# A change to a kernel

A Trainium2 kernel in raw Bass. Each change is traced through the code before it is run; then its result is given, and at the end why.

## The inputs

From the reference program:

~~~python
kernel_name = 'mk_conv_attn_hybrid_d2_conv_nchw256_r4_00a84d'
~~~

The reference program's inputs, by name, type and shape:

~~~text
x: float32 [4, 64, 16, 16]
L0_conv_Wg: float32 [32, 64]
L0_conv_bg: float32 [32]
L0_conv_Wt: float32 [32, 64]
L0_conv_bt: float32 [32]
L0_conv_Wp: float32 [32, 64]
L0_conv_bp: float32 [32]
L0_conv_Wo: float32 [64, 32]
L0_conv_bo: float32 [64]
L1_attn_W_attn: float32 [64, 192]
L1_attn_W_proj: float32 [64, 64]
L1_ffn_Wr: float32 [64, 8]
L1_ffn_br: float32 [8]
L1_ffn_W1: float32 [8, 64, 64]
L1_ffn_b1: float32 [8, 64]
L1_ffn_g1: float32 [8, 64]
L1_ffn_be1: float32 [8, 64]
L1_ffn_m1: float32 [8, 64]
L1_ffn_v1: float32 [8, 64]
L1_ffn_W2: float32 [8, 64, 64]
L1_ffn_b2: float32 [8, 64]
L1_ffn_g2: float32 [8, 64]
L1_ffn_be2: float32 [8, 64]
L1_ffn_m2: float32 [8, 64]
L1_ffn_v2: float32 [8, 64]
L1_ffn_Wo: float32 [8, 64, 64]
L1_ffn_bo: float32 [8, 64]
~~~

## The kernel

This version passes the check below. Parts that the changes do not touch are left out, as marked.

~~~python
from contextlib import ExitStack
import numpy as np
import concourse.bass as bass
from concourse import mybir
F32 = mybir.dt.float32
F32R = mybir.dt.float32r
BF16 = mybir.dt.bfloat16
ALU = mybir.AluOpType
ACT = mybir.ActivationFunctionType
X = mybir.AxisListType.X
P = 128
MASKED = -3.0e38
EPS_LN = 1e-5
EPS_BN = 1e-3
SHAPES = dict(B=4, C=64, CI=32, E=8)
ROWS = {"conv": SHAPES["C"] + 1}
ROLE_THETA, ROLE_PHI, ROLE_Q, ROLE_K = range(4)
PACKS = {
    "conv": (("th4", 256), ("vx", 129), ("g", 65), ("woT", 64)),
    "ident": (("ident", 128), ("roles", 4), ("experts", 8)),
    "attn": (("qk", 256), ("v", 64), ("proj", 64), ("causal", 128), ("bn", 40)),
    "ffn": (("w1", 512), ("w2", 512), ("wo", 256), ("wr", 8), ("br", 8), ("bo", 128)),
}
def columns(pack):
    at, start = {}, 0
    for name, n in PACKS[pack]:
        at[name] = slice(start, start + n)
        start += n
    return at, start
def laid_out(inputs):
    w = {n: np.asarray(inputs[n]) for n in inputs}
    C, CI, E = SHAPES["C"], SHAPES["CI"], SHAPES["E"]
# ... lines 33 to 37 left out
    B, N = w["x"].shape[0], w["x"].shape[2] * w["x"].shape[3]
# ... lines 39 to 83 left out
def conv_attention_moe(nc, a):
    B, C, H, W = a["out"].shape
    N = H * W
    CI, E = SHAPES["CI"], SHAPES["E"]
    NB = N // P
    HEADS, HS = 4, C // 4
    PAIRS = E * C // P
    assert (B, C, N, CI, NB, E, PAIRS) == (4, 64, 256, 32, 2, 8, 4)
    SB = 2
    HW = 2 * HS
    CX = 2 * C + 1
    with ExitStack() as ctx:
        def sb(name, shape, dt=F32):
            return ctx.enter_context(nc.sbuf_tensor(name, shape, dt))
        def ps(name, shape):
            return ctx.enter_context(nc.psum_tensor(name, shape, F32))
        def sem(name):
            return ctx.enter_context(nc.semaphore(name))
# ... lines 102 to 122 left out
        ones_r = sb("ones_r", [P, P], F32R)
# ... lines 124 to 134 left out
        def per_batch(name, shape, dt=F32):
            return [sb(f"{name}{b}", shape, dt) for b in range(B)]
        def two(name, shape, dt=F32):
            return [sb(f"{name}{i}", shape, dt) for i in range(2)] * (B // 2)
        x1 = sb("x1", [C + 1, B, N])
        f_tmp = per_batch("f_tmp", [P, 2, N], F32R)
        th_s = per_batch("th_s", [P, N], F32R)
        ph_s = per_batch("ph_s", [P, N], F32R)
        vx = per_batch("vx", [P, NB, CX])
        m1 = per_batch("m1", [P, NB])
        diag1 = per_batch("diag1", [P, NB, P], F32R)
        p1 = per_batch("p1", [P, NB, N])
# ... lines 147 to 149 left out
        ln = [dict(st=per_batch(f"ln{i}_st", [P, NB, 6]), mv=per_batch(f"ln{i}_mv", [P, NB, 2]),
                   var=per_batch(f"ln{i}_var", [P, NB]), rs=per_batch(f"ln{i}_rs", [P, NB]),
                   xs=per_batch(f"ln{i}_xs", [P, NB, 2, C]))
              for i in range(2)]
# ... lines 154 to 175 left out
        cw = sb("cw", [P, N])
        h2 = sb("h2", [P, PAIRS, B * N])
        o_sb = sb("o_sb", [P, B // SB, N])
        A = ps("A", [P, 3, 512])
        PR = [ps(f"PR{i}", [P, 512]) for i in range(2)]
        Q = [ps(f"Q{i}", [P, 512]) for i in range(2)]
        M = ps("M", [P, 512])
        sums = [A[:, 2, 0:N], PR[0][:, 0:N]]
        pv1 = [Q[(b + 1) % 2][:, 0:NB * (C + 1)].rearrange("p (n c) -> p n c", n=NB) for b in range(B)]
        vps = M[:, 0:NB * C]
        pv2 = M[:, N:2 * N]
        uT = M[:, 0:N]
        yTps = M[0:C, N:2 * N]
        x_in = [sem(f"x_in{i}") for i in range(2)]
        conv_in, ident_in, attn_in, ffn_in, out_done = map(
            sem, ("conv_in", "ident_in", "attn_in", "ffn_in", "out_done"))
        warm_ok = sem("warm_ok")
        filled = sem("filled")
        v_const = sem("v_const")
        vx_w, vxw_ok = sem("vx_w"), sem("vxw_ok")
        bn_step, bn_pow, wr_ok, sel_ok = map(sem, ("bn_step", "bn_pow", "wr_ok", "sel_ok"))
        f_ps, vx_ps, f_rnd, f_split, vx_ok = map(sem, ("f_ps", "vx_ps", "f_rnd", "f_split", "vx_ok"))
        s1_ps, m1_ok, d1_ok, s1t_ps, p1_ok, pv1_ps, r1_ok, t1_ok = map(
            sem, ("s1_ps", "m1_ok", "d1_ok", "s1t_ps", "p1_ok", "pv1_ps", "r1_ok", "t1_ok"))
        for i, l in enumerate(ln):
            for n in ("stats", "aggr", "eps", "pow", "xs", "T", "TT"):
                l["s_" + n] = sem(f"ln{i}_s_{n}")
        q_ps, k_ps, v_ps, q_rnd, k_rnd, k_split, q_ok, k_ok, v_ok = map(
            sem, ("q_ps", "k_ps", "v_ps", "q_rnd", "k_rnd", "k_split", "q_ok", "k_ok", "v_ok"))
        s2a_ps, s2b_ps, m2_ok, d2a_ok, d2b_ok, s2t_ps, p2_ok = map(
            sem, ("s2a_ps", "s2b_ps", "m2_ok", "d2a_ok", "d2b_ok", "s2t_ps", "p2_ok"))
        pv2_ps, u_ok, uT_ps, r2_ok, y2_ok, yT_ps, y_ok, pj_ps, t2_ok = map(
            sem, ("pv2_ps", "u_ok", "uT_ps", "r2_ok", "y2_ok", "yT_ps", "y_ok", "pj_ps", "t2_ok"))
        rows_done = sem("rows_done")
        layer_ps, relu_ok, xsum_ok = map(sem, ("layer_ps", "relu_ok", "xsum_ok"))
        g_ps, g_step, g_exp, g_ok, gT_ps, gT_ok, wb_ps, cw_ps, cw_ok = map(
            sem, ("g_ps", "g_step", "g_exp", "g_ok", "gT_ps", "gT_ok", "wb_ps", "cw_ps", "cw_ok"))
        gated, l3_ps, o_ok = map(sem, ("gated", "l3_ps", "o_ok"))
        STEPS, LAG = 13, 2
        FILL = {"loads": 10, 1: 4, 4: 4, "router": 2}
        def schedule(even, odd):
            for slot in range(STEPS + LAG * (B - 1)):
                for step in (even, odd)[slot % 2]:
                    b = (slot - int(step)) // LAG
                    if 0 <= b < B:
                        yield step, b
        def diagonal(engine, out, m):
            n = m.shape[1]
            return engine.tensor_tensor(out, neg_ident[:, :].unsqueeze(1).to_broadcast([P, n, P]),
                                        m.unsqueeze(2).to_broadcast([P, n, P]), ALU.mult)
        def own_columns(v2_b, start):
            return v2_b[:, :, :, start:start + HS]
        SETS = [(0, 1), (2,), (3,)]
        SET_ENDS = {batches[-1]: s for s, batches in enumerate(SETS[:-1])}
        LAYERS = 2 * PAIRS
        def layer(s, i, q):
            n = LAYERS * s + PAIRS * i + q
            return n, (Q if s == len(SETS) - 1 else PR)[n % 2][:, 0:len(SETS[s]) * N]
        def columns_of(s):
            return slice(SETS[s][0] * N, (SETS[s][-1] + 1) * N)
        block = ctx.enter_context(nc.Block())
        @block.sync
        def _(sp):
            sp.dma_start(x1[:, 0, :], a["x1"][:, 0, :]).then_inc(x_in[0], 16)
            sp.dma_start(x1[:, 1:B, :], a["x1"][:, 1:B, :]).then_inc(x_in[1], 16)
            sp.dma_start(packs["attn"][:, :], a["pack_attn"]).then_inc(attn_in, 16)
            sp.dma_start(packs["ffn"][:, :], a["pack_ffn"]).then_inc(ffn_in, 16)
            ov = a["out"].rearrange("(s t) c h w -> s (t c) (h w)", t=SB)
            for s in range(B // SB):
                sp.wait_ge(o_ok, s + 1)
                sp.dma_start(ov[s], o_sb[:, s, :]).then_inc(out_done, 16)
            sp.wait_ge(out_done, 16 * (B // SB))
        @block.gpsimd
        def _(pool):
            pool.memset(ones_f[:, :], 1.0).then_inc(filled, 1)
            pool.memset(half[:, :], -0.5).then_inc(filled, 1)
            for i in range(2):
                pool.memset(own_columns(v2[i], HS), 1.0).then_inc(filled, 1)
            def root(i, b):
                pool.wait_ge(ln[i]["s_eps"], b + 1)
                pool.tensor_tensor(ln[i]["rs"][b][:, :], ln[i]["var"][b][:, :], half[:, 0:NB],
                                   ALU.pow).then_inc(ln[i]["s_pow"], 1)
            for step, b in schedule(even=(10, 6), odd=(9, 7, 3, 1)):
                if step == 1:
                    if b == 0:
                        pool.wait_ge(v_const, 2)
                        pool.wait_ge(filled, 2)
                    pool.wait_ge(m1_ok, b + 1)
                    diagonal(pool, diag1[b][:, :, :], m1[b][:, :]).then_inc(d1_ok, 1)
                if step == 3:
                    root(0, b)
                if step == 7 and b == 0:
                    pool.wait_ge(bn_step, 1)
                    pool.tensor_tensor(bn_rs[:, :, :].rearrange("p a q -> p (a q)"),
# ... lines 270 to 278 left out
                if step == 10 and 0 < b < B - 1:
                    pool.wait_ge(ln[1]["s_TT"], b + 1)
                    if b > 1:
                        pool.wait_ge(xsum_ok, b - 1)
# ... lines 283 to 286 left out
        def _(act):
            act.dma_start(packs["conv"][:, :], a["pack_conv"]).then_inc(conv_in, 16)
            act.dma_start(packs["ident"][:, :], a["pack_ident"]).then_inc(ident_in, 16)
            def copy(out, in_):
                return act.activation(out, in_, ACT.Copy)
            act.wait_ge(vx_w, 1)
            copy(conv_vx[:, 0:C], Q[1][0:C + 1, 0:C]).then_inc(vxw_ok, 1)
            def relu(s, i, q):
                n, bank = layer(s, i, q)
                out = (h2 if i else h1)[:, q, columns_of(s)]
                act.wait_ge(layer_ps, n + 1)
                act.activation(out, bank, ACT.Relu, bias=bn_c[:, i, q:q + 1],
                               scale=bn_s[:, i, q:q + 1]).then_inc(relu_ok, 1)
            def xT_copy(i, b, out, bank):
                act.wait_ge(ln[i]["s_T"], b + 1)
                copy(out, bank[:, 0:N]).then_inc(ln[i]["s_TT"], 1)
            for step, b in schedule(even=(12, 10, 8, 8.2, 4, 2, 0, 0.1), odd=(11, 7, 5, 5.1, 5.2, 5.3)):
                if step == 0:
                    act.wait_ge(f_ps, b + 1)
                    copy(f_tmp[b][:, :, :], Q[b % 2][:, :].rearrange("p (t n) -> p t n", t=2)).then_inc(f_rnd, 1)
                if step == 0.1:
                    act.wait_ge(vx_ps, b + 1)
                    copy(vx[b][:, :, :], PR[0][:, 0:NB * CX].rearrange("p (n c) -> p n c", n=NB)).then_inc(vx_ok, 1)
                if step == 2:
                    act.wait_ge(s1t_ps, b + 1)
                    act.activation(p1[b][:, :, :], Q[b % 2][:, :].rearrange("p (n i) -> p n i", n=NB),
                                   ACT.Exp).then_inc(p1_ok, 1)
                if step == 4:
                    xT_copy(0, b, xT[b][:, :], PR[1])
                if step == 5:
                    act.wait_ge(v_ps, b + 1)
                    act.wait_ge(filled, 3 + b % 2)
                    if b > 1:
                        act.wait_ge(pv2_ps, b - 1)
                    copy(own_columns(v2[b], 0), vps.rearrange("p (n h d) -> p n h d", n=NB, h=HEADS)).then_inc(v_ok, 1)
                if step == 5.1:
                    if b > 1:
                        act.wait_ge(q_ok, b - 1)
                    act.wait_ge(q_ps, b + 1)
                    copy(qk_tmp[b][:, 0, :], PR[0][:, :]).then_inc(q_rnd, 1)
                if step == 5.2:
                    if b > 1:
                        act.wait_ge(k_ok, b - 1)
                    act.wait_ge(k_ps, b + 1)
                    copy(qk_tmp[b][:, 1, :], PR[1][:, :]).then_inc(k_rnd, 1)
                if step == 5.3:
                    act.wait_ge(k_split, b + 1)
                    copy(k_s[b][:, :, :].rearrange("p g n -> p (g n)"), PR[1][:, :]).then_inc(k_ok, 1)
                if step == 7:
                    if b > 1:
# ... lines 337 to 344 left out
                    copy(u_s[b][:, :], pv2).then_inc(u_ok, 1)
                if step == 8.2:
                    act.wait_ge(yT_ps, b + 1)
                    copy(yT[b][:, :], yTps).then_inc(y_ok, 1)
                if step == 10:
                    xT_copy(1, b, x2T[:, b, :], Q[1])
                if step in (11, 12) and b in SET_ENDS:
                    act.wait_ge(bn_step, 5)
                    for q in range(PAIRS):
                        relu(SET_ENDS[b], step - 11, q)
            last = len(SETS) - 1
            act.wait_ge(g_step, 2)
            act.activation(ge[:, :, :], gl[:, :, :], ACT.Exp).then_inc(g_exp, 1)
            for q in range(PAIRS - 1):
                relu(last, 0, q)
            act.wait_ge(gT_ps, 1)
            copy(gwT[:, :], M[0:2 * E, N:2 * N]).then_inc(gT_ok, 1)
            relu(last, 0, PAIRS - 1)
            relu(last, 1, 0)
            act.wait_ge(cw_ps, 1)
            copy(cw[:, :], M[:, 0:N]).then_inc(cw_ok, 1)
            for q in range(1, PAIRS):
                relu(last, 1, q)
        @block.vector
        def _(v):
            def mul_add(out, in0, scalar, in1):
                return v.scalar_tensor_tensor(out=out, in0=in0, scalar=scalar, in1=in1, op0=ALU.mult, op1=ALU.add)
            v.memset(warm[:, :], 0.0).then_inc(warm_ok, 1)
            v.memset(ones_r[:, :].bitcast(F32), 1.0).then_inc(v_const, 1)
            v.wait_ge(ident_in, 16)
            v.tensor_scalar(neg_ident[:, :], ident, -1.0, None, ALU.mult).then_inc(v_const, 1)
            v.tensor_copy(ident_bf[:, :], ident).then_inc(v_const, 1)
            v.tensor_scalar(minus_hi[:, :], ident, role[ROLE_K], None, ALU.mult).then_inc(v_const, 1)
            def mask_constant():
                v.wait_ge(attn_in, 16)
                v.tensor_copy(causal_bf[:, :], packs["attn.causal"]).then_inc(v_const, 1)
            def norm_parameters(part):
                g, bb, m, var, be = (bn[:, :, j, :] for j in range(5))
                if part == 0:
                    v.wait_ge(attn_in, 16)
                    v.tensor_scalar(bn_var[:, :, :], var, EPS_BN, None, ALU.add).then_inc(bn_step, 1)
                    v.tensor_tensor(bn_d[:, :, :], bb, m, ALU.subtract).then_inc(bn_step, 1)
                    return
# ... lines 388 to 393 left out
            def expert_weights():
                v.wait_ge(ffn_in, 16)
                v.tensor_copy(pair_sel[:, :, :], packs["ident.experts"][0:2 * E, :].unsqueeze(2).to_broadcast([2 * E, E, C]))\
                    .then_inc(sel_ok, 1)
                v.tensor_scalar(wr4[:, :], wr, 1.0 / B, None, ALU.mult).then_inc(wr_ok, 1)
            def layer_norm(i, b, t, ready):
                l = ln[i]
                v.wait_ge(ready, b + 1)
                for n in range(NB):
                    v.bn_stats(l["st"][b][:, n, :], t[:, n, :]).then_inc(l["s_stats"], 1)
                for n in range(NB):
                    v.wait_ge(l["s_stats"], NB * b + n + 1)
                    v.bn_aggr(l["mv"][b][:, n, :], l["st"][b][:, n, :]).then_inc(l["s_aggr"], 1)
                v.wait_ge(l["s_aggr"], NB * (b + 1))
                v.tensor_scalar(l["var"][b][:, :], l["mv"][b][:, :, 1], EPS_LN, None, ALU.add).then_inc(l["s_eps"], 1)
            def normed(i, b, t):
                l = ln[i]
                v.wait_ge(l["s_pow"], b + 1)
                for n in range(NB):
                    v.tensor_scalar(l["xs"][b][:, n, :, :], t[:, n, :].unsqueeze(1).to_broadcast([P, 2, C]),
                                    l["mv"][b][:, n, 0:1], l["rs"][b][:, n:n + 1],
                                    ALU.subtract, ALU.mult).then_inc(l["s_xs"], 1)
            for step, b in schedule(even=(6, 8.1, 6.1, 6.2, 8, 2, 0), odd=(9, 9.1, 7, 5.1, 3, 3.1, 1)):
                if step == 0:
                    v.wait_ge(f_rnd, b + 1)
                    for i, (out, r) in enumerate(((th_s, ROLE_THETA), (ph_s, ROLE_PHI))):
                        mul_add(out[b][:, :], f_tmp[b][:, i, :].bitcast(F32), role[r],
                                Q[b % 2][:, i * N:(i + 1) * N]).then_inc(f_split, 1)
                if step == 1:
                    v.wait_ge(s1_ps, b + 1)
                    v.tensor_reduce(m1[b][:, :], Q[(b + 1) % 2][:, :].rearrange("p (n j) -> p n j", n=NB), X,
                                    ALU.max).then_inc(m1_ok, 1)
                if step == 2 and b == 0:
                    mask_constant()
                    norm_parameters(0)
                if step == 3:
                    v.wait_ge(pv1_ps, b + 1)
                    v.reciprocal(r1[b][:, :], pv1[b][:, :, C]).then_inc(r1_ok, 1)
                    v.wait_ge(r1_ok, b + 1)
                    v.wait_ge(vx_ok, b + 1)
                    for n in range(NB):
                        i = mul_add(t1[b][:, n, :], pv1[b][:, n, 0:C], r1[b][:, n:n + 1], vx[b][:, n, C + 1:CX])
                    i.then_inc(t1_ok, 1)
                    layer_norm(0, b, t1[b], t1_ok)
                if step == 3.1:
# ... lines 439 to 443 left out
                if step == 5.1:
                    v.wait_ge(q_rnd, b + 1)
                    mul_add(q_s[b][:, :, :].rearrange("p g n -> p (g n)"), qk_tmp[b][:, 0, :].bitcast(F32),
                            role[ROLE_Q], PR[0][:, :]).then_inc(q_ok, 1)
                if step == 6:
                    v.wait_ge(s2a_ps, b + 1)
                    v.tensor_reduce(m2[b][:, 0, :], A[:, 0, :].rearrange("p (h j) -> p h j", h=HEADS), X,
                                    ALU.max).then_inc(m2_ok, 1)
                if step == 6.1:
                    v.wait_ge(s2b_ps, 2 * (b + 1))
                    v.tensor_reduce(m2[b][:, 1, :].rearrange("p (g t) -> p t g", t=2),
                                    A[:, 1:3, :].rearrange("p t (g j) -> p t g j", g=2), X,
                                    ALU.max).then_inc(m2_ok, 1)
                if step == 6.2:
                    if b > 1:
# ... lines 459 to 463 left out
                if step == 8.1:
# ... lines 465 to 468 left out
                    v.tensor_tensor(y2[b][:, :, :, :], by_head[:, :, :, 0:HS],
                                    r2[b][:, :, :].unsqueeze(3).to_broadcast([P, NB, HEADS, HS]),
                                    ALU.mult).then_inc(y2_ok, 1)
                if step == 9:
                    v.wait_ge(pj_ps, b + 1)
                    v.tensor_tensor(t2[b][:, :, :], Q[0][:, 0:NB * C].rearrange("p (n c) -> p n c", n=NB),
                                    t1[b][:, :, :], ALU.add).then_inc(t2_ok, 1)
                    layer_norm(1, b, t2[b], t2_ok)
                if step == 9.1:
                    normed(1, b, t2[b])
            v.wait_ge(g_ps, 1)
            logits = M[:, 0:NB * E].rearrange("p (n e) -> p n e", n=NB)
            v.tensor_reduce(gm[:, :], logits, X, ALU.max).then_inc(g_step, 1)
            v.wait_ge(g_step, 1)
            v.tensor_tensor(gl[:, :, :], logits, gm[:, :].unsqueeze(2).to_broadcast([P, NB, E]),
# ... lines 484 to 495 left out
            for s in range(B // SB):
                for q in range(PAIRS):
                    v.wait_ge(relu_ok, layer(len(SETS) - 1 if s else 0, 1, q)[0] + 1)
                    v.wait_ge(wb_ps, q // 2 + 1)
                    h = h2[:, q, SB * N * s:SB * N * (s + 1)].rearrange("p (b n) -> p b n", b=SB)
# ... lines 501 to 508 left out
        def _(pe):
            def mm(out, lhsT, rhs, start=True, stop=True, **k):
                return pe.matmul(out, lhsT, rhs, start=start, stop=stop, **k)
            def keep_busy(step, bank):
                for _ in range(FILL[step]):
                    mm(bank, warm[:, 0:P], warm[:, 0:bank.shape[-1]])
            pe.wait_ge(warm_ok, 1)
            keep_busy("loads", M[:, :])
            pe.wait_ge(conv_in, 16)
            mm(Q[1][0:C + 1, 0:C], conv_g, conv_woT).then_inc(vx_w, 1)
            logits = [M[:, n * E:(n + 1) * E] for n in range(NB)]
            def transposed(i, b, bank):
                pe.wait_ge(ln[i]["s_xs"], NB * (b + 1))
                for n in range(NB):
                    last = pe.transpose(bank[:, n * P:(n + 1) * P],
                                        ln[i]["xs"][b][:, n, :, :].rearrange("p t c -> p (t c)"), ident)
                last.then_inc(ln[i]["s_T"], 1)
            def residual(b):
                pe.wait_ge(t2_ok, b + 1)
                for n in range(NB):
                    side = (b % SB) * C
                    mm(sums[b // SB][side:side + C, n * P:(n + 1) * P], t2[b][:, n, :], ident, start=(n == 0),
                       stop=False)
            def expert_layer(s, i, q):
                n, bank = layer(s, i, q)
                free = 0 if s == len(SETS) - 1 and i == 0 and q < 2 else n - 1
                ready = layer(s, 0, q)[0] + 1 if i else 0
                if max(free, ready) > 0:
                    pe.wait_ge(relu_ok, max(free, ready))
                if i == 0:
                    copy = slice((q % 2) * C, (q % 2) * C + C)
                    last = mm(bank, w1[copy, q * P:(q + 1) * P],
                              x2T[copy, :, :].rearrange("p b n -> p (b n)")[:, columns_of(s)])
                else:
                    last = mm(bank, w2[:, q, :], h1[:, q, columns_of(s)])
                last.then_inc(layer_ps, 1)
            for step, b in schedule(even=(12, 10, 8, 6, 8.1, 4, 8.2, 2, 2.1, 0, 0.1), odd=(11, 9, 7, 7.1, 5, 5.1, 3, 5.2, 1)):
                if step == 0:
                    pe.wait_ge(x_in[min(b, 1)], 16)
                    if b > 0:
                        pe.wait_ge(m1_ok, b)
                    for i in range(2):
                        last = mm(Q[b % 2][:, i * N:(i + 1) * N], conv_th4[:, i, :], x1[:, b, :])
                    last.then_inc(f_ps, 1)
                if step == 0.1:
                    if b == 0:
                        pe.wait_ge(vxw_ok, 1)
                    else:
                        pe.wait_ge(vx_ok, b)
                    if b >= 3:
                        pe.wait_ge(q_ok, b - 2)
                    for n in range(NB):
                        last = mm(PR[0][:, n * CX:(n + 1) * CX], x1[:, b, n * P:(n + 1) * P], conv_vx)
                    last.then_inc(vx_ps, 1)
                if step == 1:
                    if b > 0:
                        pe.wait_ge(p1_ok, b)
                    if b == 0:
                        pe.wait_ge(vxw_ok, 1)
                    keep_busy(step, Q[(b + 1) % 2][:, :])
                    pe.wait_ge(f_split, 2 * (b + 1))
                    for n in range(NB):
                        last = mm(Q[(b + 1) % 2][:, n * N:(n + 1) * N], th_s[b][:, n * P:(n + 1) * P], ph_s[b][:, :])
                    last.then_inc(s1_ps, 1)
                if step == 2:
                    if b > 0:
                        pe.wait_ge(t1_ok, b)
                    for n in range(NB):
                        mm(Q[b % 2][:, n * N:(n + 1) * N], ph_s[b][:, n * P:(n + 1) * P], th_s[b][:, :],
                           start=(n == 0), stop=False)
                if step == 2.1:
                    pe.wait_ge(d1_ok, b + 1)
                    for n in range(NB):
                        last = mm(Q[b % 2][:, n * N:(n + 1) * N], ones_r[:, :],
                                  diag1[b][:, :, :].rearrange("p n i -> p (n i)"), start=False, stop=(n == NB - 1))
                    last.then_inc(s1t_ps, 1)
                if step == 3:
                    if b < B - 1:
                        pe.wait_ge(f_split, 2 * (b + 2))
                    else:
                        pe.wait_ge(t2_ok, 1)
                    pe.wait_ge(p1_ok, b + 1)
                    pe.wait_ge(vx_ok, b + 1)
                    for i in range(NB):
                        for j in range(NB):
                            last = mm(pv1[b][:, i, :], p1[b][:, j, i * P:(i + 1) * P], vx[b][:, j, 0:C + 1],
                                      start=(j == 0), stop=(j == NB - 1))
                    last.then_inc(pv1_ps, 1)
                if step == 4:
                    if b > 0:
                        pe.wait_ge(k_ok, b)
                    if b == 0:
                        pe.wait_ge(ident_in, 16)
                    keep_busy(step, PR[1][:, :])
                    transposed(0, b, PR[1])
                if step == 5:
                    if b > 1:
                        pe.wait_ge(y_ok, b - 1)
                    if b == 0:
                        pe.wait_ge(attn_in, 16)
                    pe.wait_ge(ln[0]["s_TT"], b + 1)
                    for n in range(NB):
                        last = mm(vps[:, n * C:(n + 1) * C], xT[b][0:C, n * P:(n + 1) * P], attn_v)
                    last.then_inc(v_ps, 1)
                if step == 5.1:
                    pe.wait_ge(ln[0]["s_TT"], b + 1)
                    pe.wait_ge(vx_ok, min(b + 3, B))
                    for g in range(2):
                        for i in range(2):
                            copy = slice(i * C, i * C + C)
                            last = mm(PR[i][:, g * N:(g + 1) * N], attn_qk[copy, g * P:(g + 1) * P], xT[b][copy, :],
                                      start=(g == 0), stop=(g == 1))
                            if g == 1:
# ... lines 622 to 628 left out
                def rows(s, h, cols):
                    return s[b][64 * (h % 2):64 * (h % 2) + 64, h // 2, cols]
                def scores(bank, t, g, left, right, left_cols, right_cols, start):
                    return mm(bank[:, g, :], rows(left, 2 * g + t, left_cols), rows(right, 2 * g + t, right_cols),
                              start=start, stop=False)
                def mask(out, left, right, heads, stop):
                    return mm(out, left[:, :], right[:, :].unsqueeze(1).to_broadcast([P, heads, P]), start=False,
                              stop=stop)
                first, second, both = slice(0, P), slice(P, N), slice(0, N)
                if step == 6:
                    if b > 0:
                        pe.wait_ge(p2_ok, 2 * b)
                    else:
                        pe.wait_ge(v_const, 5)
                    pe.wait_ge(q_ok, b + 1)
                    pe.wait_ge(k_ok, b + 1)
                    mixed = A[:, 0, :].rearrange("p (g t j) -> p t g j", g=2, t=2)
                    wide = [A[:, 1 + t, :].rearrange("p (g j) -> p g j", g=2) for t in range(2)]
                    scores(mixed[:, 0, :, :], 0, 0, q_s, k_s, first, first, True)
                    scores(wide[1], 1, 0, q_s, k_s, second, both, True)
                    scores(mixed[:, 0, :, :], 0, 1, q_s, k_s, first, first, False).then_inc(rows_done, 1)
# ... lines 650 to 675 left out
                if step == 7.1:
# ... lines 677 to 679 left out
                    for t in range(2):
                        last = mm(A[:, t, :].rearrange("p (g i) -> p g i", g=2), ones_r[:, :], by_head[:, t, :, :],
                                  start=False)
                        if t == 0:
                            last.then_inc(s2t_ps, 1)
                    mm(A[:, 2, :].rearrange("p (h i) -> p h i", h=HEADS), ones_r[:, :], diag2[b][:, :, 1, :],
                       start=False).then_inc(s2t_ps, 1)
                if step == 8:
                    pe.wait_ge(v_ok, min(b + 2, B))
                    if b > 0:
                        pe.wait_ge(y_ok, b)
                    for k, order in ((0, (0, 2, 1, 3)), (1, (0, 1, 2, 3))):
                        for h in order:
                            bank = 2 if k else h % 2
                            if h < 2:
                                pe.wait_ge(p2_ok, 2 * b + 1 + min(bank, 1))
                            weights = p2[b][:, 2, h * P:(h + 1) * P] if k else \
                                p2[b][:, bank, (h // 2) * N:(h // 2 + 1) * N]
                            last = mm(pv2[HW * h:HW * (h + 1), (second if k else both)], v2[b][:, k, h, :], weights,
                                      start=(k == 0), stop=(k == 1))
                    last.then_inc(pv2_ps, 1)
                    if b == B - 1:
                        for early in range(SB):
                            residual(early)
                if step == 8.1:
                    pe.wait_ge(u_ok, b + 1)
                    for n in range(NB):
                        last = pe.transpose(uT[:, n * P:(n + 1) * P], u_s[b][:, n * P:(n + 1) * P], ident)
                    last.then_inc(uT_ps, 1)
                if step == 8.2:
                    pe.wait_ge(y2_ok, b + 1)
                    for n in range(NB):
                        last = pe.transpose(yTps[:, n * P:(n + 1) * P], y2[b][:, n, :, :].rearrange("p h d -> p (h d)"),
                                            ident)
                    last.then_inc(yT_ps, 1)
                if step == 9:
                    pe.wait_ge(m1_ok, B)
                    if b > 0:
                        pe.wait_ge(t2_ok, b)
                        pe.wait_ge(t1_ok, B)
                    pe.wait_ge(y_ok, b + 1)
                    for n in range(NB):
                        last = mm(Q[0][:, n * C:(n + 1) * C], yT[b][:, n * P:(n + 1) * P], attn_proj)
                    last.then_inc(pj_ps, 1)
                if step == 10:
                    pe.wait_ge(p1_ok, B)
                    if b > 0:
                        pe.wait_ge(ln[1]["s_TT"], b)
                    if b == B - 1:
                        pe.wait_ge(xsum_ok, B - 2)
                        pe.wait_ge(wr_ok, 1)
                        pe.wait_ge(y_ok, B)
                        for n in range(NB):
                            mm(logits[n], xsum[B - 3][0:C, n * P:(n + 1) * P], wr4[0:C, :], start=(n == 0), stop=False)
                            mm(logits[n], ones_f[0:1, :], br, start=False, stop=False)
                    transposed(1, b, Q[1])
                if step in (11, 12) and b in SET_ENDS:
                    if step == 11:
                        pe.wait_ge(q_ok, B)
                        pe.wait_ge(k_ok, B)
                        pe.wait_ge(ln[1]["s_TT"], b + 1)
                        pe.wait_ge(ffn_in, 16)
                    for q in range(PAIRS):
                        expert_layer(SET_ENDS[b], step - 11, q)
            def third_layer(s, q):
                pe.wait_ge(gated, PAIRS * s + q + 1)
                for t in range(SB):
                    b = SB * s + t
                    last = mm(sums[s][t * C:t * C + C, :], wo[:, q, :], h2[:, q, b * N:(b + 1) * N], start=False,
                              stop=(q == PAIRS - 1))
                if q == PAIRS - 1:
                    last.then_inc(l3_ps, 1)
            last_set = len(SETS) - 1
            pe.wait_ge(t2_ok, B)
            keep_busy("router", Q[0][:, :])
            pe.wait_ge(ln[1]["s_TT"], B)
            for n in range(NB):
                last = mm(logits[n], x2T[0:C, B - 1, n * P:(n + 1) * P], wr4[0:C, :], start=False,
# ... lines 758 to 772 left out
            for q in range(PAIRS):
                last = mm(A[:, q // 2, (q % 2) * N:(q % 2 + 1) * N],
                          pair_sel[:, 2 * q:2 * q + 2, :].rearrange("e t c -> e (t c)"), gwT[:, :])
                if q % 2:
                    last.then_inc(wb_ps, 1)
            mm(M[:, 0:N], bo, gwT[:, :].bitcast(F32)).then_inc(cw_ps, 1)
            for q in range(PAIRS):
                expert_layer(last_set, 1, q)
# ... lines 781 to 783 left out
def kernel(**inputs):
# ... lines 785 to 789 left out
    for name, v in laid_out(inputs).items():
        arrays[f"in_{name}_dram"] = v
        args[name] = nc.dram_tensor(f"in_{name}_dram", v.shape, _mybir.dt.from_np(v.dtype), kind="ExternalInput").ap()
    args["out"] = nc.dram_tensor("out_0_dram", inputs["x"].shape, _mybir.dt.float32, kind="ExternalOutput").ap()
# ... lines 794 to 797 left out
~~~

## The check

Each version is built for the chip and then run in the instruction-level simulator with its race detector on. The run must end, and the outputs must be finite and agree with the reference within bounds. A version can fail by a data race, a semaphore race, a deadlock, NaN or inf, wrong values, a read of memory that it has not written, or a refusal by the build. The simulator fills memory that was never written with NaN and refuses most reads of bytes that still belong to an earlier tile.

## Change 1, to the kernel above

~~~diff
--- before.py
+++ after.py
@@ -181,8 +181,8 @@
         Q = [ps(f"Q{i}", [P, 512]) for i in range(2)]
         M = ps("M", [P, 512])
         sums = [A[:, 2, 0:N], PR[0][:, 0:N]]
-        pv1 = [Q[(b + 1) % 2][:, 0:NB * (C + 1)].rearrange("p (n c) -> p n c", n=NB) for b in range(B)]
-        vps = M[:, 0:NB * C]
+        pv1 = [A[:, (b + 1) % 2, 0:NB * (C + 1)].rearrange("p (n c) -> p n c", n=NB) for b in range(B)]
+        vps = Q[0][:, 0:NB * C]
         pv2 = M[:, N:2 * N]
         uT = M[:, 0:N]
         yTps = M[0:C, N:2 * N]
@@ -211,14 +211,28 @@
         g_ps, g_step, g_exp, g_ok, gT_ps, gT_ok, wb_ps, cw_ps, cw_ok = map(
             sem, ("g_ps", "g_step", "g_exp", "g_ok", "gT_ps", "gT_ok", "wb_ps", "cw_ps", "cw_ok"))
         gated, l3_ps, o_ok = map(sem, ("gated", "l3_ps", "o_ok"))
-        STEPS, LAG = 13, 2
-        FILL = {"loads": 10, 1: 4, 4: 4, "router": 2}
-        def schedule(even, odd):
-            for slot in range(STEPS + LAG * (B - 1)):
-                for step in (even, odd)[slot % 2]:
-                    b = (slot - int(step)) // LAG
-                    if 0 <= b < B:
-                        yield step, b
+        FILL = {"loads": 10, "router": 2}
+        CONV_STEPS = 4
+        ATTN_SLOT = {4: 4, 5: 5, 6: 7, 7: 8, 8: 9, 9: 10, 10: 11}
+        FFN_SLOT = {11.0: 13, 11.1: 14, 12.0: 15, 12.1: 15, 12.2: 15, 12.3: 16,
+                    13.0: 16, 13.1: 16, 14.0: 16, 14.1: 16, 14.2: 17, 14.3: 17}
+        FFN_PIECES = {11.0: (0, 0, (0, 1)), 11.1: (0, 0, (2, 3)),
+                      12.0: (0, 1, (0,)), 12.1: (0, 1, (1,)), 12.2: (0, 1, (2,)), 12.3: (0, 1, (3,)),
+                      13.0: (1, 0, (0, 1)), 13.1: (1, 0, (2, 3)),
+                      14.0: (1, 1, (0,)), 14.1: (1, 1, (1,)), 14.2: (1, 1, (2,)), 14.3: (1, 1, (3,))}
+        SLOTS = 1 + max(FFN_SLOT.values())
+        def slot_of(step, b):
+            if step in FFN_SLOT:
+                return FFN_SLOT[step] if b == 0 else None
+            if step < CONV_STEPS:
+                return int(step) + b
+            return ATTN_SLOT[int(step)] + 2 * b
+        def schedule(*order):
+            for slot in range(SLOTS):
+                for step in order:
+                    for b in range(B):
+                        if slot_of(step, b) == slot:
+                            yield step, b
         def diagonal(engine, out, m):
             n = m.shape[1]
             return engine.tensor_tensor(out, neg_ident[:, :].unsqueeze(1).to_broadcast([P, n, P]),
@@ -226,7 +240,6 @@
         def own_columns(v2_b, start):
             return v2_b[:, :, :, start:start + HS]
         SETS = [(0, 1), (2,), (3,)]
-        SET_ENDS = {batches[-1]: s for s, batches in enumerate(SETS[:-1])}
         LAYERS = 2 * PAIRS
         def layer(s, i, q):
             n = LAYERS * s + PAIRS * i + q
@@ -255,7 +268,7 @@
                 pool.wait_ge(ln[i]["s_eps"], b + 1)
                 pool.tensor_tensor(ln[i]["rs"][b][:, :], ln[i]["var"][b][:, :], half[:, 0:NB],
                                    ALU.pow).then_inc(ln[i]["s_pow"], 1)
-            for step, b in schedule(even=(10, 6), odd=(9, 7, 3, 1)):
+            for step, b in schedule(9, 6, 10, 7, 3, 1):
                 if step == 1:
                     if b == 0:
                         pool.wait_ge(v_const, 2)
@@ -300,7 +313,8 @@
             def xT_copy(i, b, out, bank):
                 act.wait_ge(ln[i]["s_T"], b + 1)
                 copy(out, bank[:, 0:N]).then_inc(ln[i]["s_TT"], 1)
-            for step, b in schedule(even=(12, 10, 8, 8.2, 4, 2, 0, 0.1), odd=(11, 7, 5, 5.1, 5.2, 5.3)):
+            for step, b in schedule(10, 8, 12.0, 0, 2, 0.1, 5.1, 5.2, 8.2, 12.1, 12.2, 5.3, 5, 11.0, 7, 11.1, 12.3,
+                                    13.0, 13.1, 14.0, 14.1, 4, 14.2, 14.3):
                 if step == 0:
                     act.wait_ge(f_ps, b + 1)
                     copy(f_tmp[b][:, :, :], Q[b % 2][:, :].rearrange("p (t n) -> p t n", t=2)).then_inc(f_rnd, 1)
@@ -309,7 +323,7 @@
                     copy(vx[b][:, :, :], PR[0][:, 0:NB * CX].rearrange("p (n c) -> p n c", n=NB)).then_inc(vx_ok, 1)
                 if step == 2:
                     act.wait_ge(s1t_ps, b + 1)
-                    act.activation(p1[b][:, :, :], Q[b % 2][:, :].rearrange("p (n i) -> p n i", n=NB),
+                    act.activation(p1[b][:, :, :], Q[(b + 1) % 2][:, :].rearrange("p (n i) -> p n i", n=NB),
                                    ACT.Exp).then_inc(p1_ok, 1)
                 if step == 4:
                     xT_copy(0, b, xT[b][:, :], PR[1])
@@ -348,10 +362,11 @@
                     copy(yT[b][:, :], yTps).then_inc(y_ok, 1)
                 if step == 10:
                     xT_copy(1, b, x2T[:, b, :], Q[1])
-                if step in (11, 12) and b in SET_ENDS:
+                if step in FFN_PIECES:
+                    s, i, pairs = FFN_PIECES[step]
                     act.wait_ge(bn_step, 5)
-                    for q in range(PAIRS):
-                        relu(SET_ENDS[b], step - 11, q)
+                    for q in pairs:
+                        relu(s, i, q)
             last = len(SETS) - 1
             act.wait_ge(g_step, 2)
             act.activation(ge[:, :, :], gl[:, :, :], ACT.Exp).then_inc(g_exp, 1)
@@ -413,7 +428,7 @@
                     v.tensor_scalar(l["xs"][b][:, n, :, :], t[:, n, :].unsqueeze(1).to_broadcast([P, 2, C]),
                                     l["mv"][b][:, n, 0:1], l["rs"][b][:, n:n + 1],
                                     ALU.subtract, ALU.mult).then_inc(l["s_xs"], 1)
-            for step, b in schedule(even=(6, 8.1, 6.1, 6.2, 8, 2, 0), odd=(9, 9.1, 7, 5.1, 3, 3.1, 1)):
+            for step, b in schedule(9, 9.1, 6, 8.1, 6.1, 6.2, 3, 1, 0, 5.1, 3.1, 8, 7, 2):
                 if step == 0:
                     v.wait_ge(f_rnd, b + 1)
                     for i, (out, r) in enumerate(((th_s, ROLE_THETA), (ph_s, ROLE_PHI))):
@@ -421,7 +436,7 @@
                                 Q[b % 2][:, i * N:(i + 1) * N]).then_inc(f_split, 1)
                 if step == 1:
                     v.wait_ge(s1_ps, b + 1)
-                    v.tensor_reduce(m1[b][:, :], Q[(b + 1) % 2][:, :].rearrange("p (n j) -> p n j", n=NB), X,
+                    v.tensor_reduce(m1[b][:, :], A[:, b % 2, :].rearrange("p (n j) -> p n j", n=NB), X,
                                     ALU.max).then_inc(m1_ok, 1)
                 if step == 2 and b == 0:
                     mask_constant()
@@ -542,11 +557,16 @@
                 else:
                     last = mm(bank, w2[:, q, :], h1[:, q, columns_of(s)])
                 last.then_inc(layer_ps, 1)
-            for step, b in schedule(even=(12, 10, 8, 6, 8.1, 4, 8.2, 2, 2.1, 0, 0.1), odd=(11, 9, 7, 7.1, 5, 5.1, 3, 5.2, 1)):
+            for step, b in schedule(10, 8, 12.0, 6, 8.1, 12.1, 3, 0, 2, 2.1, 5.1, 5, 8.2, 12.2, 5.2, 11.0, 7, 7.1, 9, 11.1, 12.3,
+                                    13.0, 13.1, 14.0, 14.1, 1, 0.1, 4, 14.2, 14.3):
                 if step == 0:
                     pe.wait_ge(x_in[min(b, 1)], 16)
-                    if b > 0:
-                        pe.wait_ge(m1_ok, b)
+                    if b == 1:
+                        pe.wait_ge(vxw_ok, 1)
+                    if b > 1:
+                        pe.wait_ge(f_split, 2 * (b - 1))
+                    if b > 2:
+                        pe.wait_ge(p1_ok, b - 2)
                     for i in range(2):
                         last = mm(Q[b % 2][:, i * N:(i + 1) * N], conv_th4[:, i, :], x1[:, b, :])
                     last.then_inc(f_ps, 1)
@@ -555,38 +575,35 @@
                         pe.wait_ge(vxw_ok, 1)
                     else:
                         pe.wait_ge(vx_ok, b)
-                    if b >= 3:
-                        pe.wait_ge(q_ok, b - 2)
                     for n in range(NB):
                         last = mm(PR[0][:, n * CX:(n + 1) * CX], x1[:, b, n * P:(n + 1) * P], conv_vx)
                     last.then_inc(vx_ps, 1)
                 if step == 1:
-                    if b > 0:
-                        pe.wait_ge(p1_ok, b)
-                    if b == 0:
-                        pe.wait_ge(vxw_ok, 1)
-                    keep_busy(step, Q[(b + 1) % 2][:, :])
+                    if b > 1:
+                        pe.wait_ge(m1_ok, b - 1)
+                    if b > 2:
+                        pe.wait_ge(t1_ok, b - 2)
                     pe.wait_ge(f_split, 2 * (b + 1))
                     for n in range(NB):
-                        last = mm(Q[(b + 1) % 2][:, n * N:(n + 1) * N], th_s[b][:, n * P:(n + 1) * P], ph_s[b][:, :])
+                        last = mm(A[:, b % 2, n * N:(n + 1) * N], th_s[b][:, n * P:(n + 1) * P], ph_s[b][:, :])
                     last.then_inc(s1_ps, 1)
                 if step == 2:
-                    if b > 0:
-                        pe.wait_ge(t1_ok, b)
+                    pe.wait_ge(f_split, 2 * min(b + 2, B))
+                    if b > 1:
+                        pe.wait_ge(p1_ok, b - 1)
                     for n in range(NB):
-                        mm(Q[b % 2][:, n * N:(n + 1) * N], ph_s[b][:, n * P:(n + 1) * P], th_s[b][:, :],
+                        mm(Q[(b + 1) % 2][:, n * N:(n + 1) * N], ph_s[b][:, n * P:(n + 1) * P], th_s[b][:, :],
                            start=(n == 0), stop=False)
                 if step == 2.1:
                     pe.wait_ge(d1_ok, b + 1)
                     for n in range(NB):
-                        last = mm(Q[b % 2][:, n * N:(n + 1) * N], ones_r[:, :],
+                        last = mm(Q[(b + 1) % 2][:, n * N:(n + 1) * N], ones_r[:, :],
                                   diag1[b][:, :, :].rearrange("p n i -> p (n i)"), start=False, stop=(n == NB - 1))
                     last.then_inc(s1t_ps, 1)
                 if step == 3:
-                    if b < B - 1:
-                        pe.wait_ge(f_split, 2 * (b + 2))
-                    else:
-                        pe.wait_ge(t2_ok, 1)
+                    pe.wait_ge(m1_ok, min(b + 2, B))
+                    if b > 2:
+                        pe.wait_ge(t1_ok, b - 1)
                     pe.wait_ge(p1_ok, b + 1)
                     pe.wait_ge(vx_ok, b + 1)
                     for i in range(NB):
@@ -599,20 +616,21 @@
                         pe.wait_ge(k_ok, b)
                     if b == 0:
                         pe.wait_ge(ident_in, 16)
-                    keep_busy(step, PR[1][:, :])
                     transposed(0, b, PR[1])
                 if step == 5:
-                    if b > 1:
-                        pe.wait_ge(y_ok, b - 1)
-                    if b == 0:
-                        pe.wait_ge(attn_in, 16)
-                    pe.wait_ge(ln[0]["s_TT"], b + 1)
+                    pe.wait_ge(p1_ok, B)
+                    if b > 2:
+                        pe.wait_ge(t2_ok, b - 2)
                     for n in range(NB):
                         last = mm(vps[:, n * C:(n + 1) * C], xT[b][0:C, n * P:(n + 1) * P], attn_v)
                     last.then_inc(v_ps, 1)
                 if step == 5.1:
+                    if b == 0:
+                        pe.wait_ge(attn_in, 16)
+                        pe.wait_ge(vx_ok, B)
+                    else:
+                        pe.wait_ge(q_ok, b)
                     pe.wait_ge(ln[0]["s_TT"], b + 1)
-                    pe.wait_ge(vx_ok, min(b + 3, B))
                     for g in range(2):
                         for i in range(2):
                             copy = slice(i * C, i * C + C)
@@ -640,6 +658,7 @@
                         pe.wait_ge(p2_ok, 2 * b)
                     else:
                         pe.wait_ge(v_const, 5)
+                        pe.wait_ge(t1_ok, B)
                     pe.wait_ge(q_ok, b + 1)
                     pe.wait_ge(k_ok, b + 1)
                     mixed = A[:, 0, :].rearrange("p (g t j) -> p t g j", g=2, t=2)
@@ -685,7 +704,7 @@
                     mm(A[:, 2, :].rearrange("p (h i) -> p h i", h=HEADS), ones_r[:, :], diag2[b][:, :, 1, :],
                        start=False).then_inc(s2t_ps, 1)
                 if step == 8:
-                    pe.wait_ge(v_ok, min(b + 2, B))
+                    pe.wait_ge(v_ok, b + 1)
                     if b > 0:
                         pe.wait_ge(y_ok, b)
                     for k, order in ((0, (0, 2, 1, 3)), (1, (0, 1, 2, 3))):
@@ -713,10 +732,9 @@
                                             ident)
                     last.then_inc(yT_ps, 1)
                 if step == 9:
-                    pe.wait_ge(m1_ok, B)
+                    pe.wait_ge(v_ok, min(b + 3, B))
                     if b > 0:
                         pe.wait_ge(t2_ok, b)
-                        pe.wait_ge(t1_ok, B)
                     pe.wait_ge(y_ok, b + 1)
                     for n in range(NB):
                         last = mm(Q[0][:, n * C:(n + 1) * C], yT[b][:, n * P:(n + 1) * P], attn_proj)
@@ -733,14 +751,15 @@
                             mm(logits[n], xsum[B - 3][0:C, n * P:(n + 1) * P], wr4[0:C, :], start=(n == 0), stop=False)
                             mm(logits[n], ones_f[0:1, :], br, start=False, stop=False)
                     transposed(1, b, Q[1])
-                if step in (11, 12) and b in SET_ENDS:
-                    if step == 11:
+                if step in FFN_PIECES:
+                    s, i, pairs = FFN_PIECES[step]
+                    if i == 0:
                         pe.wait_ge(q_ok, B)
                         pe.wait_ge(k_ok, B)
-                        pe.wait_ge(ln[1]["s_TT"], b + 1)
+                        pe.wait_ge(ln[1]["s_TT"], SETS[s][-1] + 1)
                         pe.wait_ge(ffn_in, 16)
-                    for q in range(PAIRS):
-                        expert_layer(SET_ENDS[b], step - 11, q)
+                    for q in pairs:
+                        expert_layer(s, i, q)
             def third_layer(s, q):
                 pe.wait_ge(gated, PAIRS * s + q + 1)
                 for t in range(SB):
~~~

### Trace

1. Hunks in order.
- `pv1[b]` moves to `A[:, (b+1)%2]`; `vps` moves from `M` to `Q[0]`.
- New schedule: steps below 4 at slot step+b; 4→4+2b, 5→5+2b, 6 to 10→(step+1)+2b; FFN pieces at slots 13 to 17; `FILL` loses keys 1 and 4.
- `SET_ENDS` removed.
- New Pool and ACT orders.
- ACT step 2 reads `Q[(b+1)%2]`; relus go by `FFN_PIECES`.
- New DVE order; step 1 reads `A[:, b%2]`.
- PE: new order, new waits in steps 0 to 9; step 1 writes `A[:, b%2]`, steps 2 and 2.1 write `Q[(b+1)%2]`; two `keep_busy` calls removed; FFN by pieces.

2. Schedule. `SLOTS` = 18 and step 10 for b=3 sits at 17, so nothing is dropped. `FILL` is still read only as "loads" and "router". PE, as step(b):
- s0: 0(0) 0.1(0). s1: 0(1) 1(0) 0.1(1). s2: 0(2) 2(0) 2.1(0) 1(1) 0.1(2).
- s3: 3(0) 0(3) 2(1) 2.1(1) 1(2) 0.1(3). s4: 3(1) 2(2) 2.1(2) 1(3) 4(0).
- s5: 3(2) 2(3) 2.1(3) 5.1(0) 5(0) 5.2(0). s6: 3(3) 4(1). s7: 6(0) 5.1(1) 5(1) 5.2(1). s8: 7(0) 7.1(0) 4(2).
- s9: 8(0) 6(1) 8.1(0) 5.1(2) 5(2) 8.2(0) 5.2(2). s10: 7(1) 7.1(1) 9(0) 4(3). s11: 10(0) 8(1) 6(2) 8.1(1) 5.1(3) 5(3) 8.2(1) 5.2(3).
- s15: 10(2) 8(3) 12.0 8.1(3) 12.1 8.2(3) 12.2. s16: 9(3) 12.3 13.0 13.1 14.0 14.1. s17: 10(3) 14.2 14.3.

3. `Q[1]`. Is any write issued over a live read?
- 0(1) waits `vxw_ok` 1, the copy of `conv_vx` out of this bank.
- 2(0) waits `f_split` 4, DVE's reads for b=1, which follow `f_rnd`.
- 0(3) waits `p1_ok` 1. 2(2) waits `f_split` 8. 10(0) waits `p1_ok` 4.
Every writer names its last reader.

4. `Q[0]`. 0(2) waits `f_split` 2, 2(1) waits `f_split` 6, 2(3) waits `p1_ok` 2, 5(0) waits `p1_ok` 4. 9(0) waits `v_ok` 3, 5(3) waits `t2_ok` 1, 9(1) waits `v_ok` 4 and `t2_ok` 1.
Do 5(1) and 5(2) overwrite `vps` while ACT still copies it? They carry no `v_ok` wait. Just before 5(1), step 5.1(1) runs `pe.wait_ge(ln[0]["s_TT"], b + 1)` = 2. That increment rides ACT 4(1) in slot 6, queued behind ACT 5(0), the last ACT item of slot 5. For b=2, ACT 4(2) in slot 8 follows ACT 5(1) in slot 7. The Trainium skill, "PSUM — Partial Sum Buffer", gives ScalarE a strict FIFO queue and fires attached increments at completion. ACT 4(1) itself cannot start before PE 4(1), which waits `k_ok` 1. The order is indirect, through the ACT queue.

5. `A` banks 0 and 1.
- Bank 0: 1(0) writes; 1(2) waits `m1_ok` 1; 3(1) waits `m1_ok` 3; 3(3) waits `t1_ok` 2.
- Bank 1: 1(1) writes; 3(0) waits `m1_ok` 2; 1(3) waits `t1_ok` 1; 3(2) waits `m1_ok` 4.
- 6(0) waits `t1_ok` 4, raised by the last read of `pv1[3]`; `m1_ok` 4 was awaited at 3(2).
`pv1` takes 130 fp32 columns, inside one bank, and only PE and DVE touch it. No gap here.

6. Written-bits. Step 2 sets `start` at n=0 only, n=1 overwrites on cleared bits, and 2.1 follows directly on the same bank. Step 3 finishes each i before the next `start`. Between 5.1 and 5.2 PE writes only `Q[0]` and `M`, so `PR[1]` keeps its bits. No `M` write falls between the logits of 10(3) and the printed tail matmul.

7. `PR` and removed waits. 0.1(b) waits `vx_ok` b; the dropped `q_ok` wait is unneeded, since 0.1(3) in slot 3 precedes all of step 5.1. 5.1(0) waits `vx_ok` 4, later trips wait `q_ok` b. 4(b) waits `k_ok` b. The `attn_in` wait moved to 5.1, which already held the `s_TT` wait and now precedes step 5 in each slot, so `attn_v` and `xT[b]` are ready. The two `keep_busy` calls held no waits. Step 8 needs `v_ok` only to b+1, because `vps` has left `M`; `y_ok` b still guards the bank.

8. Deadlock, slots 1 to 6. DVE runs s1: 1(0) 0(1); s2: 1(1) 0(2); s3: 3(0) 1(2) 0(3) 3.1(0); s4: 3(1) 1(3) 3.1(1).
- PE 2(0) needs DVE 0(1), behind 1(0), whose `s1_ps` 1 came in slot 1.
- PE 3(1) needs `m1_ok` 3 from DVE 1(2), behind 3(0), fed in slot 3.
- PE 2.1(2) needs Pool 1(2), behind `root(0, 0)`, which needs `s_eps` 1 from DVE 3(0).
- PE 5(0) needs ACT 2(3), first in ACT's slot 5 and fed by 2.1(3).
Each wait points back to work PE has already issued.

9. Deadlock, slots 7 to 12. ACT s9 is 8(0) 5.1(2) 5.2(2) 8.2(0) 5.3(2) 5(2), compatible with PE's order; `pv2_ps` 1 for ACT 5(2) comes from 8(0). PE 8.2(0) needs DVE 8.1(0), behind 6(1), which PE has fed. 9(0) needs `v_ok` 3 from slot 9. 5(3) needs DVE 9(0) from slot 10. The bodies of PE 5.2 and 7, DVE 6.2, 7 and 8, and Pool 6 and 9 are left out. Buffer reuse: 5.1(b+2) still follows 7(b) on PE, and the skill page above says matmuls complete in program order, so two copies of `q_s` and `k_s` would suffice.

10. FFN. Layer numbers rise 0 to 15 on both PE and ACT, so `layer_ps` and `relu_ok` count one sequence. n=0 and 1 wait `q_ok` 4, `k_ok` 4 and `s_TT` 2. n=6 (12.2) waits `relu_ok` 5, from ACT 12.0 behind 8(3). n=7 waits 6, from ACT 12.1 behind 8.2(3), already fed. n=8 waits 7 and `s_TT` 3. n=14 waits 13, from slot 16. 10(3) needs `xsum_ok` 2; Pool 10(2) waits `s_TT` 3 from slot 15. No cycle appears.

11. Tail. Before the change ACT ran set 1's relus ahead of 10(3), so `pe.wait_ge(ln[1]["s_TT"], B)` implied that `PR[0]` was free. Now ACT 10(3) precedes 14.2, the relu of n=14 that reads `PR[0]`. `sums[1]` lives in `PR[0]`, so its first write needs `relu_ok` 15. `expert_layer(last_set, 0, 2)` has n=18 and waits `relu_ok` 17, which covers any write after it. The lines that first write `sums[1]` are left out, so this is neither closed nor shown to fail. The last set's `Q` banks stay covered by `t2_ok` 4 and `s_TT` 4.

12. Weighing. The printed lines show no certain fault: banks, counts and queue orders close. The riskiest printed access is step 5's write of `vps` into `Q[0]` for b=1 and 2, closed by `pe.wait_ge(ln[0]["s_TT"], b + 1)` in step 5.1. The remaining exposure is a possible race on `PR[0]` in the tail. The version is expected to pass, with a data race the likeliest alternative.

Verdict before the run: it passes the check (chance of passing: 70 in 100).

### Result

The version passed the check. It also gave the right result on a Trainium2 chip.

## Why change 1 passed

A near version failed with a data race:

~~~text
PsumBankConflict: PSUM bank conflict (core 0): Activation READ(M) and the earlier PE WRITE(M) both use PSUM bank 7, partitions 0-31, and nothing orders them: the earlier instruction is PE instruction #141 and engine Activation is only synchronized with PE instructions through #139.
Prior Instruction I-787 :  PE Matmult out=[dt.float32@M_set+64:[[512, 128], [1, 64]]] in=[dt.float32@pack_attn_set+256:[[552, 64], [1, 64]], dt.float32@xT2_set+128:[[256, 64], [1, 128]]] start_tensor_calc=True stop_tensor_calc=True tile_size=(64, 128) tile_position=(0, 0)  update:S[v_ps]++1
[cut]
~~~

From that version to this one:

~~~diff
--- before.py
+++ after.py
@@ -183,5 +183,5 @@
         sums = [A[:, 2, 0:N], PR[0][:, 0:N]]
         pv1 = [A[:, (b + 1) % 2, 0:NB * (C + 1)].rearrange("p (n c) -> p n c", n=NB) for b in range(B)]
-        vps = M[:, 0:NB * C]
+        vps = Q[0][:, 0:NB * C]
         pv2 = M[:, N:2 * N]
         uT = M[:, 0:N]
@@ -314,5 +314,5 @@
                 act.wait_ge(ln[i]["s_T"], b + 1)
                 copy(out, bank[:, 0:N]).then_inc(ln[i]["s_TT"], 1)
-            for step, b in schedule(10, 8, 12.0, 0, 2, 0.1, 5.1, 5.2, 8.2, 12.1, 12.2, 5, 5.3, 11.0, 7, 11.1, 12.3,
+            for step, b in schedule(10, 8, 12.0, 0, 2, 0.1, 5.1, 5.2, 8.2, 12.1, 12.2, 5.3, 5, 11.0, 7, 11.1, 12.3,
                                     13.0, 13.1, 14.0, 14.1, 4, 14.2, 14.3):
                 if step == 0:
@@ -558,5 +558,5 @@
                     last = mm(bank, w2[:, q, :], h1[:, q, columns_of(s)])
                 last.then_inc(layer_ps, 1)
-            for step, b in schedule(10, 8, 12.0, 6, 8.1, 12.1, 3, 0, 2, 2.1, 5.1, 8.2, 12.2, 5, 5.2, 11.0, 7, 7.1, 9, 11.1, 12.3,
+            for step, b in schedule(10, 8, 12.0, 6, 8.1, 12.1, 3, 0, 2, 2.1, 5.1, 5, 8.2, 12.2, 5.2, 11.0, 7, 7.1, 9, 11.1, 12.3,
                                     13.0, 13.1, 14.0, 14.1, 1, 0.1, 4, 14.2, 14.3):
                 if step == 0:
@@ -619,6 +619,7 @@
                     transposed(0, b, PR[1])
                 if step == 5:
-                    if b > 1:
-                        pe.wait_ge(y2_ok, b - 1)
+                    pe.wait_ge(p1_ok, B)
+                    if b > 2:
+                        pe.wait_ge(t2_ok, b - 2)
                     for n in range(NB):
                         last = mm(vps[:, n * C:(n + 1) * C], xT[b][0:C, n * P:(n + 1) * P], attn_v)
@@ -722,5 +723,4 @@
                 if step == 8.1:
                     pe.wait_ge(u_ok, b + 1)
-                    pe.wait_ge(v_ok, min(b + 2, B))
                     for n in range(NB):
                         last = pe.transpose(uT[:, n * P:(n + 1) * P], u_s[b][:, n * P:(n + 1) * P], ident)
@@ -733,5 +733,5 @@
                     last.then_inc(yT_ps, 1)
                 if step == 9:
-                    pe.wait_ge(p1_ok, B)
+                    pe.wait_ge(v_ok, min(b + 3, B))
                     if b > 0:
                         pe.wait_ge(t2_ok, b)
~~~

The weak place was `vps`. The near version keeps `vps = M[:, 0:NB * C]`. Its message names the write: `M_set+64`, `xT2_set+128`, `v_ps`, which is the second matmul of step 5 for b=2.

In that PE order, slot 9 runs 8.2(0) directly before 5(2). The reader is not printed. It is likely `copy(yT[b][:, :], yTps)` for b=0, which waits only `yT_ps` 1. The numbering fits: #139 would be the last transpose and #141 the second matmul after it.

PE's guard was `pe.wait_ge(y2_ok, b - 1)`, a VectorE count that 8.2(0) had already awaited; it says nothing of ScalarE's copy. The written columns are 64 to 127 and `yTps` is 256 to 511. The rule comes from the Trainium skill, "PSUM — Partial Sum Buffer": two engines in one bank and quadrant collide even on disjoint columns. The message agrees.

The kernel before the change also had `vps` in `M`, protected by `pe.wait_ge(y_ok, b - 1)`.

Here `vps = Q[0][:, 0:NB * C]` takes step 5 out of `M`. In `Q[0]`, `pe.wait_ge(p1_ok, B)` covers the Exp reads, and `pe.wait_ge(t2_ok, b - 2)` holds 5(3) until VectorE has read the result of 9(0). For b=1 and 2, step 5.1's wait on `ln[0]["s_TT"]` orders the write behind ScalarE's previous `vps` copy.

The trace in hindsight. Step 4 decided it: it listed the writers of `Q[0]` after `vps` moved there and closed 5(1) and 5(2) through `ln[0]["s_TT"]` 2 and 3. Step 7 noted that `vps` had left `M`, the bank of the near version's conflict. Step 8's list for slot 2 omits DVE 2(0), which waits only on `attn_in` and changes nothing in the argument.

Steps 6, 9 and 11 rested partly on left-out lines. Step 9's "two copies of `q_s` and `k_s` would suffice" was a guess at an unprinted allocation. The clean run settles step 11's doubt: the race detector reported nothing on `PR[0]` in the tail, though the ordering line is not printed. It also shows that the unprinted bodies of step 9 form no deadlock.

To carry over. When a raw Bass schedule is reordered and several views share one PSUM bank, list each TensorE write to that bank in the new order and check that its wait, or one that TensorE passed earlier, covers the last read by another engine of any column of the same bank and quadrant, directly or through a later increment of that engine.
